# A change to a kernel

A Trainium2 kernel in raw Bass. Each change is traced through the code before it is run; then its result is given, and at the end why.

## The inputs

From the reference program:

~~~python
kernel_name = 'mk_flamingo_gated_d2_seqx_r8_46d71f'
~~~

The reference program's inputs, by name, type and shape:

~~~text
x: float32 [8, 100, 256]
ctx_512: float32 [8, 1444, 64]
g_xattn: float32 [2]
g_ffn: float32 [2]
L0_xattn_Wq: float32 [256, 256]
L0_xattn_Wkv_expand: float32 [512, 64]
L0_xattn_Wout: float32 [256, 256]
L0_ffn_router_w: float32 [8, 256]
L0_ffn_gate_up_proj: float32 [8, 256, 1024]
L0_ffn_down_proj: float32 [8, 512, 256]
L0_ffn_shared_gate_w: float32 [256, 512]
L0_ffn_shared_up_w: float32 [256, 512]
L0_ffn_shared_down_w: float32 [512, 256]
L1_xattn_Wq: float32 [2048, 256]
L1_xattn_w_kc_q: float32 [16, 128, 192]
L1_xattn_w_kc_kv: float32 [16, 128, 64]
L1_xattn_W_qr: float32 [16, 192, 64]
L1_xattn_W_kr: float32 [16, 64, 64]
L1_xattn_Wo: float32 [256, 2048]
L1_ffn_ln1_w: float32 [256]
L1_ffn_ln2_w: float32 [256]
L1_ffn_Wq: float32 [256, 4096]
L1_ffn_Wk: float32 [256, 512]
L1_ffn_Wv: float32 [256, 512]
L1_ffn_Wo: float32 [4096, 256]
L1_ffn_Wr: float32 [256, 32]
L1_ffn_expert_bias: float32 [32]
L1_ffn_Wg: float32 [32, 256, 128]
L1_ffn_Wu: float32 [32, 256, 128]
L1_ffn_Wd: float32 [32, 128, 256]
L1_ffn_Wsg: float32 [256, 128]
L1_ffn_Wsu: float32 [256, 128]
L1_ffn_Wsd: float32 [128, 256]
~~~

## The kernel

This version passes the check below. Parts that the changes do not touch are left out, as marked.

~~~python
import concourse.bass as bass
from concourse import mybir
from contextlib import ExitStack
fp32 = mybir.dt.float32
fp32r = mybir.dt.float32r
bf16 = mybir.dt.bfloat16
u32 = mybir.dt.uint32
ALU = mybir.AluOpType
ACT = mybir.ActivationFunctionType
AX = mybir.AxisListType
def flamingo(nc, a, out, scratch, sorted_x, sorted_y):
    P = 128
    B, S, D = a["ctx_T"].shape[0], a["rope_q"].shape[2], a["xT"].shape[0]
    T = B * S
    NC = D // P
    HALF = T // 2
    HB = B // 2
# ... lines 18 to 35 left out
    SEG = [(0, 482), (482, 482), (964, SK - 964)]
# ... lines 37 to 46 left out
    with ctx:
        def sb(name, shape, dt=fp32, stack=ctx):
            return stack.enter_context(nc.sbuf_tensor(name, shape, dt))
        def sem(name):
            return ctx.enter_context(nc.semaphore(name))
        xT = sb("xT", [P, NC, T])
        hT = sb("hT", [P, NC, T])
        xc = sb("xc", [P, NC, T])
        sq = sb("sq", [P, NC, T])
        rstd = sb("rstd", [P, T])
        ident = sb("ident", [P, P])
        identb = sb("identb", [P, P], bf16)
        mean_w = sb("mean_w", [P, P])
        causal = sb("causal", [S, S], bf16)
        hmask = sb("hmask", [P, HPC])
        gates = sb("gates", [P, 4])
# ... lines 63 to 68 stand in the diff
        below0 = sb("below0", [S, E0, E0])
        tiles0 = sb("tiles0", [S, NT, E0])
        sooner = sb("sooner", [S, S], bf16)
        onesb = sb("onesb", [S, S], bf16)
        zerof = sb("zerof", [P, D])
        rwT = sb("rwT", [P, NC, E0])
        wr = sb("wr", [P, NC, E1])
        ebias = sb("ebias", [S, E1])
        PS = ctx.enter_context(nc.psum_tensor("PS", [P, 8, 512], fp32))
# ... lines 78 to 88 left out
        att0 = dict(D=sb("d0", [S, 3, HPC, S], stack=st), P=sb("p0", [S, 2, HPC, S], stack=st),
                    T=sb("pt0", [S, 2, HPC, S], stack=st), mx=sb("mx0", [S, 2, HPC], stack=st),
# ... lines 91 to 152 left out
        kvs = rstd[0:KP, 0:KT * DC].rearrange("p (t d) -> p t d", d=DC)
# ... lines 154 to 178 left out
        accp = [t.rearrange("p (g n) -> p g n", g=2) for t in (xc[0:KP, 0], hT[0:KP, 1])]
        accd = xc[0:KP, 1].rearrange("p (g n) -> p g n", g=2)
        craw, crec, csum = sq[:, 0, 0:GC], sq[:, 0, GC:2 * GC], sq[:, 1, 0:GC]
        cx = hT[:, 0].rearrange("p (j s) -> p j s", s=S)
# ... lines 183 to 185 left out
        h1 = sb("h1", [P, NC, T], stack=st)
        R = sb("R", [P, NC, T], stack=st)
# ... lines 188 to 200 left out
        o2 = sb("o2", [P, 2, HG, HB, S], stack=st2)
# ... lines 202 to 214 left out
        ws2 = sb("ws2", [S, B], stack=st)
        wi2 = sb("wi2", [S, B], stack=st)
        rT2 = sb("rT2", [E1, T], stack=st)
        moe1 = moe_memory("e1", st)
        st.close()
        stage = sem("stage")
# ... lines 221 to 228 stand in the diff
        RTR = ("lg", "lge", "top", "sig", "wt", "t", "te", "st", "x")
        ro0 = {k: sem(f"ro0_{k}") for k in ("lg", "lge", "top", "sig", "x", "oh", "rk", "pos", "eid", "tt", "tok")}
        ro2 = {k: sem(f"ro2_{k}") for k in RTR}
        ms0 = {k: sem(f"m0_{k}") for k in ("wgu", "wdn", "wsh", "sc", "xt", "xe", "gu", "sg", "am", "at", "ae", "y", "ye",
                                           "sgu", "ssg", "sam", "sd", "cb", "res", "zero")}
        ms0["ld"], ms0["st"] = ([sem(f"m0_{k}{i}") for i in range(4)] for k in ("ld", "st"))
        ms0["back"] = [sem(f"m0_back{i}") for i in range(2)]
        ms1 = {k: sem(f"m1_{k}") for k in ("gu", "sg", "act", "aw", "ah", "al", "d", "whi", "wlo", "hh", "hl")}
        ms1["ld"] = [sem(f"m1_ld{i}") for i in range(4)]
        xa = {k: sem(f"xa_{k}") for k in ("rope", "f", "fe", "fd", "qh", "qhe", "qb", "rp", "rr", "qp",
                                          "qlo", "qhi", "qst")}
# ... lines 240 to 248 stand in the diff
            eng.drain().then_inc(stage, 1)
            eng.wait_ge(stage, turn * ENG)
        ST_N0, ST_PROJ0, ST_ATT0, ST_OUT0, ST_N1, ST_MOE0, ST_N2 = range(1, 8)
# ... lines 252 to 259 stand in the diff
        UNITS = (0, 0, 0, 0, 2, 4, 6, 8, 11, 14, 16, 18, 21, 24, 27, 30, 31, 33, 36, 39, 39, 39, 39, 39, 39)
        ADDS = (1, 1, 2, None, 3, 4, 5, None, 6, 7, 8, None)
        def key_rows(t):
            return KP if t < KT - 1 else KL
        def slots_before_rows(b):
            return NU + 1 + (0 if b == 0 else NU + 1 + (b - 1) * (NU + 2))
# ... lines 266 to 273 left out
        def unit2(v):
            x, k, i = v // HG, v % HG // 4, v % 4
            return x, k, x % 2 * HB + i
        def query_bank(n):
            return 4 + n if n < 4 else 4 + n % 2
        def half(h):
            return slice(h * HALF, (h + 1) * HALF)
        def toks(b):
            return slice(b * S, (b + 1) * S)
        @block.sync
        def _(sp):
            for c in range(NC):
                sp.dma_start(xT[:, c, :], a["xT"].rearrange("(c p) t -> c p t", p=P)[c]).then_inc(ld_x, 16)
# ... lines 287 to 291 left out
            sp.dma_start(graw[:, 0:2], a["g_xattn"].rearrange("(o n) -> o n", o=1).to_broadcast([P, 2])).then_inc(ld_small, 16)
            sp.dma_start(graw[:, 2:4], a["g_ffn"].rearrange("(o n) -> o n", o=1).to_broadcast([P, 2])).then_inc(ld_small, 16)
            with nc.allow_non_contiguous_dma(reason="two weights a partition"):
                for n, w in enumerate(("L1_ffn_ln1_w", "L1_ffn_ln2_w")):
                    sp.dma_start(ln_w[:, n, :], a[w].rearrange("(c p) -> p c", p=P)).then_inc(ld_small, 16)
            sp.dma_start(wr[:], a["L1_ffn_Wr"].rearrange("(c p) e -> p c e", p=P)).then_inc(ld_small, 16)
            sp.dma_start(ebias[:], a["L1_ffn_expert_bias"].rearrange("(o n) -> o n", o=1).to_broadcast([S, E1])).then_inc(ld_small, 16)
            gu0 = a["L0_ffn_gate_up_proj"].rearrange("e (c p) n -> e p c n", p=P)
            dn0 = a["L0_ffn_down_proj"].rearrange("e (j p) n -> e p j n", p=P)
            sp.wait_ge(made, 13)
            sp.dma_start(sorted_x.rearrange("(n p) d -> p n d", p=P), zerof[:, None, :].to_broadcast([P, NT, D])).then_inc(ms0["zero"], 16)
# ... lines 303 to 306 left out
            def route_store(ro, rT, dst, E):
                sp.wait_ge(ro["te"], 2)
                sp.dma_start(dst, rT[:, :]).then_inc(ro["st"], 16)
# ... lines 310 to 324 left out
            for w, src in ((wsg, "L0_ffn_shared_gate_w"), (wsu, "L0_ffn_shared_up_w"), (wsd, "L0_ffn_shared_down_w")):
                sp.dma_start(w[:], a[src].rearrange("(c p) n -> p c n", p=P)).then_inc(ms0["wsh"], 16)
# ... lines 327 to 368 left out
            for tab, src in ((kcosT, "rope_kcosT"), (ksinT, "rope_ksinT"), (kcosN, "rope_kcosN"), (ksinN, "rope_ksinN")):
                sp.dma_start(tab[:], a[src]).then_inc(xb["tab"], 16)
# ... lines 371 to 393 left out
            sp.dma_start(wk2[:], a["L1_ffn_Wk"].rearrange("(c p) n -> p c n", p=P)).then_inc(fs["ldk"], 16)
            sp.dma_start(wv2[:], a["L1_ffn_Wv"].rearrange("(c p) n -> p c n", p=P)).then_inc(fs["ldk"], 16)
            for n in range(2):
                sp.dma_start(rope2[:, n, :], a["rope_f"][n]).then_inc(fs["ldk"], 16)
# ... lines 398 to 419 left out
            def load_routing(v, j):
                sp.dma_start(m1["wb"][:, j, :], scratch[bass.ds(v + E0, 1), :].to_broadcast([P, T])).then_inc(ms1["ld"][j], 16)
# ... lines 422 to 446 left out
        def _(pool):
# ... lines 448 to 455 left out
            pool.iota(steps0[:], pattern=[[P, CEIL]], base=0, channel_multiplier=0,
                      allow_small_or_imprecise_dtypes=True).then_inc(made, 1)
            pool.iota(tiles0[:], pattern=[[1, NT], [0, E0]], base=0, channel_multiplier=0,
                      allow_small_or_imprecise_dtypes=True).then_inc(made, 1)
            pool.memset(below0[:], 1.0).then_inc(made, 1)
            pool.memset(sooner[:], 1.0).then_inc(made, 1)
            pool.memset(onesb[:], 1.0).then_inc(made, 1)
            pool.memset(zerof[:], 0.0).then_inc(made, 1)
            pool.wait_ge(made, 13)
            pool.affine_select(out=ident[:], in_=ident[:], compare_op=ALU.not_equal, fill=1.0, base=0,
                               pattern=[[-1, P]], channel_multiplier=1).then_inc(made, 1)
            pool.affine_select(out=causal[:], in_=causal[:], compare_op=ALU.is_ge, fill=MASKED, base=0,
                               pattern=[[-1, S]], channel_multiplier=1).then_inc(made, 1)
            pool.affine_select(out=hmask[:], in_=hmask[:], compare_op=ALU.is_ge, fill=0.0, base=0,
                               pattern=[[-HD0, HPC]], channel_multiplier=1).then_inc(made, 1)
            pool.affine_select(out=below0[:], in_=below0[:], compare_op=ALU.is_ge, fill=0.0, base=-1,
                               pattern=[[1, E0], [-1, E0]], channel_multiplier=0).then_inc(made, 1)
            pool.affine_select(out=sooner[:], in_=sooner[:], compare_op=ALU.is_ge, fill=0.0, base=-1,
                               pattern=[[1, S]], channel_multiplier=-1).then_inc(made, 1)
            pool.wait_ge(made, 18)
            pool.affine_select(out=hmask[:], in_=hmask[:], compare_op=ALU.is_ge, fill=0.0, base=HD0 - 1,
                               pattern=[[HD0, HPC]], channel_multiplier=-1).then_inc(made, 1)
            pool.tensor_copy(identb[:], ident[:]).then_inc(made, 1)
            for t in range(ST_N0, ST_ATT0):
                end_stage(pool, t)
            def normalise(m, n0, u):
                pool.wait_ge(at["rec"], n0 + u + 1)
                if u >= 2:
                    pool.wait_ge(at["t"], n0 + u - 1)
                pool.tensor_tensor(m["P"][:, u % 2], m["D"][:, u % 3],
                                   m["sm"][:, u % 3, :, None].to_broadcast([S, HPC, S]), ALU.mult).then_inc(at["norm"], 1)
            def expand_keys(u):
# ... lines 488 to 490 left out
                pool.tensor_tensor(kx[:, u % 4], k0T[:, c, None, toks(b)].to_broadcast([P, HPC, S]),
                                   hmask[:, :, None].to_broadcast([P, HPC, S]), ALU.mult).then_inc(p0["kx"], 1)
# ... lines 493 to 512 left out
            def low_weights(m, ms, v, slot, first):
# ... lines 514 to 516 left out
                pool.tensor_tensor(m["wl"][:, slot], m["wf"][:, slot], m["wh"][:, slot].bitcast(fp32),
                                   ALU.subtract).then_inc(ms["wlo"], 1)
# ... lines 519 to 526 left out
            for b in range(B):
                pool.indirect_dma_start(back[:, b, :], None, sorted_y, bass.IndirectOffsetOnAxis(ap=pos[:, b:b + 1], axis=0),
                                        bounds_check=NT * P - 1).then_inc(ms0["back"][b // HB], 16)
            for t in range(ST_MOE0, ST_XA):
                end_stage(pool, t)
            def rotate_turned(b, n):
                g, k = n // 3, n % 3
                cols = slice(SEG[g][0], SEG[g][0] + SEG[g][1])
                if k == 0:
# ... lines 536 to 538 left out
                    pool.tensor_tensor(ksw1[:, cols], ksw1[:, cols], ksinT[:, cols], ALU.mult).then_inc(xb["rot"], 1)
                elif k == 1:
                    pool.tensor_tensor(krt[:, cols], krt[:, cols], kcosT[:, cols], ALU.mult).then_inc(xb["rot"], 1)
                else:
                    pool.wait_ge(xb["rot"], 9 * b + 3 * g + 2)
                    pool.tensor_tensor(krt[:, cols], krt[:, cols], ksw1[:, cols], ALU.add).then_inc(xb["rot"], 1)
            def rotate_values(b, k):
                kv = kvn[:, b % 2]
                if k == 0:
                    pool.wait_ge(xb["tab"], 64)
                    pool.wait_ge(xb["ldn"], 32 * (b + 1))
                    pool.tensor_tensor(kvs, kvs, ksinN[:], ALU.mult).then_inc(xb["nrot"], 1)
                elif k == 1:
                    pool.tensor_tensor(kv, kv, kcosN[:], ALU.mult).then_inc(xb["nrot"], 1)
                else:
                    pool.wait_ge(xb["nrot"], 3 * b + 2)
                    pool.tensor_tensor(kv, kv, kvs, ALU.add).then_inc(xb["nrot"], 1)
            for u in range(2 * H1):
# ... lines 557 to 559 left out
                pool.tensor_tensor(rr[:, u % 2, 0], rp[:, u % 2, 0], rp[:, u % 2, 1], ALU.subtract).then_inc(xa["rr"], 1)
                pool.tensor_tensor(rr[:, u % 2, 1], rp[:, u % 2, 2], rp[:, u % 2, 3], ALU.add).then_inc(xa["rr"], 1)
# ... lines 562 to 573 left out
            def add_probabilities(b, s):
                n, t, i = b * SP_ + s, s % KT, b * 2 + s // KT
                if t == 0 or ADDS[t] is None:
# ... lines 577 to 579 left out
                if t == 1:
                    if i >= 2:
                        pool.wait_ge(xb["ad"], 3 * i - 3)
                    pool.tensor_tensor(acc, prob[:, (n - 1) % RING], prob[:, n % RING], ALU.add).then_inc(xb["ap"], 1)
                else:
                    pool.wait_ge(xb["ap"], 8 * i + ADDS[t] - 1)
                    pool.tensor_tensor(acc, acc, prob[:, n % RING], ALU.add).then_inc(xb["ap"], 1)
# ... lines 587 to 599 left out
            for t in range(ST_N3, ST_F):
                end_stage(pool, t)
            def add_queries(n):
                pool.wait_ge(fs["qs"], n + 1)
                q = q2[:, n // HG % 2, n % HG]
                pool.tensor_tensor(q, q, qt[:, n % 2], ALU.add).then_inc(fs["qa"], 1)
            def normalise2(v):
# ... lines 607 to 609 left out
                pool.tensor_tensor(p2[:, v % 2], d2[:, v % 3], sm2[:, v % 3, :, None].to_broadcast([S, 4, S]),
                                   ALU.mult).then_inc(at["norm"], 1)
# ... lines 612 to 618 left out
            end_stage(pool, ST_F)
            end_stage(pool, ST_R1)
# ... lines 621 to 624 left out
                    low_weights(moe1, ms1, it * 4 + j, j, first)
            low1(0, True, begin=1)
            with pool.Fori(1, E1 // 4) as it:
                low1(it, False)
            low_weights(moe1, ms1, E1, 0, False)
            end_stage(pool, ST_MOE1)
# ... lines 631 to 650 stand in the diff
                for h in range(2):
                    act.wait_ge(p0["q"], c * 2 + h + 1)
                    act.activation(q0T[:, c, half(h)], PS[:, c * 2 + h, 0:HALF], ACT.Copy).then_inc(p0["qe"], 1)
            for b in range(0, B, 2):
                act.wait_ge(p0["v"], b // 2 + 1)
                act.activation(v0[:, b:b + 2, :], PS[0:S, b // 2, :].rearrange("p (b n) -> p b n", b=2),
                               ACT.Copy)
            end_stage(act, ST_PROJ0)
            def exps(m, n0, u, scale):
                act.wait_ge(at["sub"], n0 + u + 1)
                act.activation(m["D"][:, u % 3], m["D"][:, u % 3], ACT.Exp, scale=scale).then_inc(at["exp"], 1)
            def keep_transposed(m, n0, u):
                act.wait_ge(at["t"], n0 + u + 1)
                if u >= 2:
                    act.wait_ge(at["pv"], n0 + u - 1)
                act.activation(m["T"][:, u % 2].rearrange("p (k h) s -> p k (h s)", k=2), PS[0:S, 4:6, 0:4 * S],
                               ACT.Copy).then_inc(at["pte"], 1)
            def keep0(u):
                act.wait_ge(at["pv"], u + 1)
                act.activation(o0T[:, u % NC, toks(u // NC)], PS[:, 6 + u % 2, 0:S], ACT.Copy).then_inc(at["pve"], 1)
# ... lines 671 to 679 left out
            norm("n1", None)
# ... lines 681 to 684 left out
            for b in range(B):
                act.wait_ge(ro0["tt"], b // 2 + 1)
                act.activation(htok[:, b, :], PS[0:S, 4 + b // 2, (b % 2) * D:(b % 2 + 1) * D], ACT.Copy,
                               scale=sg0[:, b:b + 1]).then_inc(ro0["tok"], 1)
            def shared_gate(n, bank):
# ... lines 690 to 692 left out
                act.activation(ssg[:, n % 2], PS[:, bank, 0:HALF], ACT.Silu).then_inc(ms0["ssg"], 1)
# ... lines 694 to 753 left out
            for s in range(2 * H1 + 3):
# ... lines 755 to 760 left out
                if u >= 0:
                    act.wait_ge(xa["qp"], u + 1)
                    dst = qs[:, (u % 2) * HB:(u % 2) * HB + HB, u // 2, :]
                    act.activation(dst[0:DC], PS[0:DC, 6 + u % 2, 0:HALF].rearrange("p (b s) -> p b s", s=S), ACT.Copy).then_inc(xa["qhi"], 1)
# ... lines 765 to 774 left out
            def high_queries(b):
# ... lines 776 to 779 left out
                act.activation(qm2[:, b % 2], qs[0:DC + 2, b].rearrange("p h s -> p (h s)"), ACT.Copy,
                               scale=keep[:, 0:1]).then_inc(xb["q2"], 1)
            def probabilities(b, s):
                n, k = b * SP_ + s, key_rows(s % KT)
                act.wait_ge(xb["s"], n + 1)
                if n >= RING:
# ... lines 786 to 788 left out
                    if ADDS[t] is None:
# ... lines 790 to 807 left out
            for b in range(B + 1):
                for s in range(SP_ if b < B else 8):
# ... lines 810 to 819 left out
                        probabilities(b, s)
                    if s == 2 and more:
                        high_keys(b + 1, 0)
                        high_queries(b + 1)
                        high_keys(b + 1, 1)
# ... lines 825 to 833 stand in the diff
                if n >= 4:
                    act.wait_ge(fs["ka"], n - 3)
                for lo, hi in ((slice(0, H), slice(H, P)), (slice(H, P), slice(0, H))):
                    act.activation(ksw[lo, n % 4], PS[hi, n, 0:HALF], ACT.Copy).then_inc(fs["kw"], 1)
            for b in range(B):
                act.wait_ge(fs["v"], b + 1)
                act.activation(v2[:, b, :], PS[0:S, b, :], ACT.Copy).then_inc(fs["ve"], 1)
            def swap_queries(n):
# ... lines 842 to 844 left out
                bank = query_bank(n)
                act.activation(qsw[0:H, n % 2], PS[H:P, bank, 0:HALF], ACT.Copy).then_inc(fs["qw"], 1)
                act.activation(qsw[H:P, n % 2], PS[0:H, bank, 0:HALF], ACT.Copy).then_inc(fs["qw"], 1)
            def exps2(v):
                act.wait_ge(at["sub"], U0 + v + 1)
                act.activation(d2[:, v % 3], d2[:, v % 3], ACT.Exp, scale=SCALE1).then_inc(at["exp"], 1)
# ... lines 851 to 855 left out
            def keep_values2(v):
# ... lines 857 to 860 left out
                act.activation(o2[:, x % 2, 4 * k:4 * k + 4, b % HB, :], PS[:, 3, 0:4 * S].rearrange("p (h s) -> p h s", s=S),
# ... lines 862 to 873 left out
            end_stage(act, ST_F)
            norm("r1", R)
            end_stage(act, ST_R1)
            act.activation(moe1["hh"][:], h1[:], ACT.Copy).then_inc(ms1["hh"], 1)
# ... lines 878 to 881 left out
            for h in range(2):
                act.wait_ge(ro2["t"], h + 1)
                act.activation(rT2[:, half(h)], PS[0:E1, 2 + h, 0:HALF], ACT.Copy).then_inc(ro2["te"], 1)
# ... lines 885 to 889 left out
                if k == 0:
                    high_act(moe1, ms1, 2 * E1 - 1, 7, False)
                gate(moe1, ms1, 2 * E1 + k, k, False)
                high_act(moe1, ms1, 2 * E1 + k, k, False, "act")
            end_stage(act, ST_MOE1)
# ... lines 895 to 919 stand in the diff
            for c in range(NC):
                for h in range(2):
                    dve.wait_ge(p0["k"], c * 2 + h + 1)
                    dve.tensor_copy(k0T[:, c, half(h)], PS[:, 4 + c * 2 + h, 0:HALF])
            end_stage(dve, ST_PROJ0)
            def shift(m, n0, u):
                banks = PS[0:S, 2 * (u % 2):2 * (u % 2) + 2, 0:4 * S].rearrange("p k (h s) -> p k h s", h=4)
                dve.wait_ge(at["s"], n0 + u + 1)
                dve.tensor_reduce(m["mx"][:, u % 2].rearrange("p (k h) -> p k h", k=2), banks, AX.X, ALU.max).then_inc(at["mx"], 1)
                dve.wait_ge(at["mx"], n0 + u + 1)
                if u >= 3:
                    dve.wait_ge(at["norm"], n0 + u - 2)
                dve.tensor_tensor(m["D"][:, u % 3].rearrange("p (k h) s -> p k h s", k=2), banks,
                                  m["mx"][:, u % 2].rearrange("p (k h) -> p k h", k=2)[:, :, :, None].to_broadcast([S, 2, 4, S]),
                                  ALU.subtract).then_inc(at["sub"], 1)
            def inverse_sum(m, n0, u):
                dve.wait_ge(at["exp"], n0 + u + 1)
                dve.tensor_reduce(m["mx"][:, u % 2], m["D"][:, u % 3], AX.X, ALU.add).then_inc(at["sum"], 1)
                dve.wait_ge(at["sum"], n0 + u + 1)
                dve.reciprocal(m["sm"][:, u % 3], m["mx"][:, u % 2]).then_inc(at["rec"], 1)
            def softmax_units(m, n0, count):
                for s in range(count + 1):
                    if s >= 1:
                        inverse_sum(m, n0, s - 1)
                    if s < count:
                        shift(m, n0, s)
            softmax_units(att0, 0, B * NC)
            end_stage(dve, ST_ATT0)
            def residual(done, base, gcol):
                for c in range(NC):
                    for h in range(2):
                        if done is not None:
                            dve.wait_ge(done, c * 2 + h + 1)
                        dve.scalar_tensor_tensor(xT[:, c, half(h)], PS[:, base + 2 * c + h, 0:HALF], gates[:, gcol:gcol + 1],
                                                 xT[:, c, half(h)], ALU.mult, ALU.add)
# ... lines 955 to 957 left out
            norm("n1", xT, hT)
# ... lines 959 to 971 left out
            dve.tensor_tensor(rt0[:], ixf0[:, :, None].to_broadcast([S, B, E0]),
                              iota0[:, None, :].to_broadcast([S, B, E0]), ALU.is_equal).then_inc(ro["oh"], 1)
# ... lines 974 to 976 left out
            dve.tensor_tensor(over0[:], count[:, :, None].to_broadcast([S, E0, CEIL]),
                              steps0[:, None, :].to_broadcast([S, E0, CEIL]), ALU.is_gt).then_inc(ro["x"], 1)
            dve.wait_ge(ro["x"], B + 2)
            dve.tensor_reduce(til0[:], over0[:], AX.X, ALU.add).then_inc(ro["x"], 1)
            dve.wait_ge(ro["x"], B + 3)
            dve.tensor_tensor(pre0[:], til0[:, None, :].to_broadcast([S, E0, E0]), below0[:], ALU.mult).then_inc(ro["x"], 1)
            dve.wait_ge(ro["x"], B + 4)
            dve.tensor_reduce(off0[:], pre0[:], AX.X, ALU.add).then_inc(ro["x"], 1)
            dve.wait_ge(ro["x"], B + 5)
            dve.scalar_tensor_tensor(base0[:], off0[:, None, :].to_broadcast([S, B, E0]), float(P), rank, ALU.mult, ALU.add).then_inc(ro["x"], 1)
            dve.wait_ge(ro["x"], B + 6)
            dve.tensor_tensor(own0[:], base0[:], rt0[:], ALU.mult).then_inc(ro["x"], 1)
            dve.wait_ge(ro["x"], B + 7)
            dve.tensor_reduce(posf[:], own0[:], AX.X, ALU.add).then_inc(ro["x"], 1)
            dve.wait_ge(ro["x"], B + 8)
            dve.tensor_copy(pos[:], posf[:]).then_inc(ro["pos"], 1)
            dve.tensor_tensor(end0[:], off0[:], til0[:], ALU.add).then_inc(ro["x"], 1)
            dve.wait_ge(ro["x"], B + 9)
            dve.tensor_tensor(past0[:], end0[:, None, :].to_broadcast([S, NT, E0]), tiles0[:], ALU.is_le).then_inc(ro["x"], 1)
            dve.wait_ge(ro["x"], B + 10)
            dve.tensor_reduce(eidf[:], past0[:], AX.X, ALU.add).then_inc(ro["x"], 1)
            dve.wait_ge(ro["x"], B + 11)
            dve.tensor_scalar(eid[:], eidf[:], float(E0 - 1), None, ALU.min).then_inc(ro["eid"], 1)
            def shared_product(n, bank):
                dve.wait_ge(ms0["ssg"], n + 1)
                if n >= 4:
                    dve.wait_ge(ms0["sd"], n - 3)
                dve.tensor_tensor(sact[:, n % 4], ssg[:, n % 2], PS[:, bank, 0:HALF], ALU.mult).then_inc(ms0["sam"], 1)
            def tile_product(i):
# ... lines 1006 to 1008 left out
                dve.tensor_tensor(actt[:, i % 2], sgt[:, i % 2], PS[:, 4 * (i % 2) + 1, 0:I0], ALU.mult).then_inc(ms0["am"], 1)
# ... lines 1010 to 1014 left out
            def moe_residual(h, bank, ready, count):
                dve.wait_ge(ready, count)
                for c in range(NC):
                    dve.scalar_tensor_tensor(xT[:, c, half(h)], PS[:, bank + c, 0:HALF], gates[:, 2:3], xT[:, c, half(h)],
                                             ALU.mult, ALU.add).then_inc(ms0["res"], 1)
# ... lines 1020 to 1037 left out
            def product(m, ms, n, k, first, slot=None, q=None):
# ... lines 1039 to 1041 left out
                if slot is None:
                    dve.tensor_tensor(m["act"][:, k % 4], m["sg"][:, k % 2], PS[:, 2 * (k % 2) + 1, 0:HALF], ALU.mult).then_inc(ms["act"], 1)
                else:
                    dve.tensor_tensor(m["aw"][:, k % 2], m["sg"][:, k % 2], PS[:, 2 * (k % 2) + 1, 0:HALF], ALU.mult).then_inc(ms["act"], 1)
                    dve.wait_ge(ms["act"], n + 1)
                    dve.tensor_tensor(m["act"][:, k % 4], m["aw"][:, k % 2], m["wb"][:, slot, half(q)], ALU.mult).then_inc(ms["aw"], 1)
            def low_act(m, ms, n, k):
                dve.wait_ge(ms["ah"], n + 1)
                dve.tensor_tensor(m["al"][:, k % 4], m["act"][:, k % 4], m["ah"][:, k % 4].bitcast(fp32),
                                  ALU.subtract).then_inc(ms["al"], 1)
# ... lines 1052 to 1065 left out
            for u in range(2 * H1 + 2):
                if u < 2 * H1:
# ... lines 1068 to 1074 left out
                    dve.tensor_tensor(o[0], lo, cosl, ALU.mult).then_inc(xa["rp"], 1)
                    dve.tensor_tensor(o[1], hi, sinl, ALU.mult).then_inc(xa["rp"], 1)
                    dve.tensor_tensor(o[2], hi, cosh, ALU.mult).then_inc(xa["rp"], 1)
                    dve.tensor_tensor(o[3], lo, sinh, ALU.mult).then_inc(xa["rp"], 1)
                w = u - 2
                if w >= 0:
                    dve.wait_ge(xa["qlo"], w + 1)
                    dst = qs[:, (w % 2) * HB:(w % 2) * HB + HB, w // 2, :]
                    dve.tensor_tensor(dst[DC:P], PS[DC:P, 6 + w % 2, 0:HALF].rearrange("p (b s) -> p b s", s=S),
                                      qlo[DC:P, w % 2].bitcast(fp32).rearrange("p (b s) -> p b s", s=S),
                                      ALU.subtract).then_inc(xa["qst"], 1)
            end_stage(dve, ST_XA)
            slot, freed = iter(range(1 << 20)), iter(range(1, 1 << 20))
            def low_keys(b, g):
                cols = slice(SEG[g][0], SEG[g][0] + SEG[g][1])
                dve.wait_ge(xb["kth"], 3 * b + g + 1)
                dve.tensor_tensor(kl2[0:DC, b % 2, cols], krt[0:DC, cols], kth[0:DC, b % 2, cols].bitcast(fp32),
                                  ALU.subtract).then_inc(xb["kl"], 1)
# ... lines 1093 to 1100 left out
            def maxima_rows(b):
# ... lines 1102 to 1107 left out
                dve.tensor_tensor(nml[:], PS[0:MT, 4 + k % 3, 0:P], nmh[:].bitcast(fp32), ALU.subtract).then_inc(xb["free"], 1)
                next(freed)
            def add_probabilities(i, s):
                if s == 8:
                    n = i * KT + 7
                    dve.wait_ge(xb["ex"], n + 1)
                    dve.tensor_tensor(accd, prob[:, (n - 4) % RING], prob[:, n % RING], ALU.add).then_inc(xb["ad"], 1)
                elif s == 0:
# ... lines 1116 to 1118 left out
                    dve.tensor_tensor(accd[0:KL], accd[0:KL], prob[0:KL, n % RING], ALU.add).then_inc(xb["ad"], 1)
                else:
                    dve.wait_ge(xb["ap"], 8 * i + 8)
                    dve.wait_ge(xb["ad"], 3 * i + 2)
                    dve.tensor_tensor(accd, accd, accp[i % 2], ALU.add).then_inc(xb["ad"], 1)
            def inverse_sums(i, j):
                dve.wait_ge(xb["sums"], i + 1)
                dve.reciprocal(crec[:, j * S:(j + 1) * S], csum[:, j * S:(j + 1) * S]).then_inc(xb["inv"], 1)
            def normalise_context(i):
                dve.wait_ge(xb["inv"], 4 * i + 4)
                dve.wait_ge(xb["raw"], i + 1)
                dve.tensor_tensor(cx[:, 4 * (i % 2):4 * (i % 2) + 4], craw.rearrange("p (j s) -> p j s", s=S),
                                  crec.rearrange("p (j s) -> p j s", s=S), ALU.mult).then_inc(xb["cx"], 1)
            def latent_residual(b):
                k = next(slot)
                dve.wait_ge(xb["fill"], k + 1)
                for c in range(NC):
                    dst = xT[:, c, toks(b)]
                    last = dve.scalar_tensor_tensor(dst, PS[:, 4 + k % 3, c * S:(c + 1) * S], gates[:, 1:2], dst, ALU.mult, ALU.add)
# ... lines 1138 to 1146 left out
            for b in range(B + 1):
                for s in range(SP_ if b < B else 15):
# ... lines 1149 to 1168 left out
                        negative_maxima(b + 1, k)
                        maxima_rows(b + 1)
                    if s >= 20:
                        inverse_sums(2 * b, s - 20)
                    if s == 23:
                        normalise_context(2 * b)
# ... lines 1175 to 1185 stand in the diff
                k_ = kr[:, n // 2, half(n % 2)].rearrange("p (b s) -> p b s", s=S)
# ... lines 1187 to 1195 stand in the diff
                dve.tensor_tensor(q2[:, n // HG % 2, n % HG].rearrange("p (b s) -> p b s", s=S),
                                  PS[:, query_bank(n), 0:HALF].rearrange("p (b s) -> p b s", s=S), cq, ALU.mult).then_inc(fs["qc"], 1)
                if n >= 2:
                    dve.wait_ge(fs["qa"], n - 1)
                dve.tensor_tensor(qt[:, n % 2].rearrange("p (b s) -> p b s", s=S), qsw[:, n % 2].rearrange("p (b s) -> p b s", s=S),
                                  sn, ALU.mult).then_inc(fs["qs"], 1)
            def shift2(v):
                bank = PS[0:S, v % 2, 0:4 * S].rearrange("p (h s) -> p h s", s=S)
                dve.wait_ge(at["s"], U0 + v + 1)
                dve.tensor_reduce(mx2[:, v % 2], bank, AX.X, ALU.max).then_inc(at["mx"], 1)
                dve.wait_ge(at["mx"], U0 + v + 1)
                if v >= 3:
                    dve.wait_ge(at["norm"], U0 + v - 2)
                dve.tensor_tensor(d2[:, v % 3], bank, mx2[:, v % 2, :, None].to_broadcast([S, 4, S]),
                                  ALU.subtract).then_inc(at["sub"], 1)
            def inverse_sum2(v):
                dve.wait_ge(at["exp"], U0 + v + 1)
                dve.tensor_reduce(su2[:, v % 3], d2[:, v % 3], AX.X, ALU.add).then_inc(at["sum"], 1)
                dve.wait_ge(at["sum"], U0 + v + 1)
                dve.reciprocal(sm2[:, v % 3], su2[:, v % 3]).then_inc(at["rec"], 1)
            def add_outputs(x, c):
                dve.wait_ge(fs["o"], 2 * x + c + 1)
                r = R[:, c, half(x % 2)]
                dve.tensor_tensor(r, r, PS[:, 6 + c, 0:HALF], ALU.add).then_inc(fs["oa"], 1)
# ... lines 1220 to 1230 left out
            end_stage(dve, ST_F)
            norm("r1", R, h1, 1)
            end_stage(dve, ST_R1)
            dve.wait_ge(ms1["hh"], 1)
            dve.tensor_tensor(moe1["hl"][:], h1[:], moe1["hh"][:].bitcast(fp32), ALU.subtract).then_inc(ms1["hl"], 1)
            ro = ro2
            dve.wait_ge(ro["sig"], 1)
            dve.tensor_tensor(lg2[:], sc2[:], ebias[:, None, :].to_broadcast([S, B, E1]), ALU.add).then_inc(ro["lge"], 1)
# ... lines 1239 to 1245 left out
            dve.tensor_scalar(wf2[:], rp2[:], 3e38, None, ALU.is_equal).then_inc(ro["x"], 1)
            dve.wait_ge(ro["x"], B + 1)
            dve.tensor_tensor(wf2[:], wf2[:], sc2[:], ALU.mult).then_inc(ro["x"], 1)
            dve.wait_ge(ro["x"], B + 2)
            dve.tensor_reduce(ws2[:], wf2[:], AX.X, ALU.add).then_inc(ro["x"], 1)
            dve.wait_ge(ro["x"], B + 3)
# ... lines 1252 to 1257 stand in the diff
            with dve.Fori(1, E1 // 4) as it:
                slices(moe1, ms1, it * 4, 4, False, True)
            slices(moe1, ms1, E1, 1, False, False)
            low_act(moe1, ms1, 2 * E1 + 1, 1)
            end_stage(dve, ST_MOE1)
# ... lines 1263 to 1271 stand in the diff
        def _(pe):
# ... lines 1273 to 1290 stand in the diff
            for c in range(NC):
                for h in range(2):
                    for i in range(NC):
                        last = mm(PS[:, c * 2 + h, 0:HALF], wq0T[:, i, c * P:(c + 1) * P], hT[:, i, half(h)],
                                  start=(i == 0), stop=(i == NC - 1))
                    last.then_inc(p0["q"], 1)
            for c in range(NC):
                for h in range(2):
                    mm(PS[:, 4 + c * 2 + h, 0:HALF], wkv0T[:, c * P:(c + 1) * P], c0T[:, half(h)],
                       start=True, stop=True).then_inc(p0["k"], 1)
            for b in range(0, B, 2):
                pe.wait_ge(p0["qe"], b // 2 + 1)
                for i in range(2):
                    last = mm(PS[0:S, b // 2, i * D:(i + 1) * D], c0T[:, toks(b + i)], wkv0T[:, D:2 * D], start=True, stop=True)
                last.then_inc(p0["v"], 1)
            end_stage(pe, ST_PROJ0)
            def transpose_unit(m, n0, u):
                pe.wait_ge(at["norm"], n0 + u + 1)
                if u >= 1:
                    pe.wait_ge(at["pte"], n0 + u)
                for h in range(HPC):
                    last = pe.transpose(PS[0:S, 4 + h // 4, (h % 4) * S:(h % 4 + 1) * S], m["P"][:, u % 2, h, :], ident[0:S, 0:S])
                last.then_inc(at["t"], 1)
            def scores0(u):
# ... lines 1315 to 1318 left out
                for k in range(2):
                    bank = PS[0:S, 2 * (u % 2) + k, 0:4 * S]
                    mm(bank.rearrange("p (h s) -> p h s", s=S), identb[0:S, 0:S], causal[:, None, :].to_broadcast([S, 4, S]), start=True, stop=False)
                    last = mm(bank, q0T[:, c, toks(b)], kx[:, u % 4, 4 * k:4 * k + 4, :].rearrange("p h s -> p (h s)"),
# ... lines 1323 to 1341 left out
            for c in range(NC):
                for h in range(2):
                    for i in range(NC):
                        last = mm(PS[:, c * 2 + h, 0:HALF], wo0T[:, i, c * P:(c + 1) * P], o0T[:, i, half(h)],
# ... lines 1346 to 1348 left out
            norm("n1", xT)
            end_stage(pe, ST_N1)
            def route(ro, tokens, w, E, wt):
                for b in range(B):
                    for c in range(NC):
                        last = mm(PS[0:S, 0, b * E:(b + 1) * E], tokens[:, c, toks(b)], w[:, c, :], start=(c == 0), stop=(c == NC - 1))
                last.then_inc(ro["lg"], 1)
                pe.wait_ge(ro["wt"], 1)
                for h in range(2):
                    for j in range(HB):
                        last = pe.transpose(PS[0:E, 2 + h, j * S:(j + 1) * S], wt[:, h * HB + j, :], ident[0:S, 0:S])
# ... lines 1360 to 1385 left out
            def shared_down(n, bank, stop=True):
# ... lines 1387 to 1390 left out
                last.then_inc(ms0["sd"], 1)
# ... lines 1392 to 1422 left out
            def combine(h, bank, first):
                pe.wait_ge(ms0["back"][h], 16 * HB)
# ... lines 1425 to 1562 left out
            def queries_keys(b, u):
# ... lines 1564 to 1571 left out
                bank = PS[:, next_slot((xb["free"], next(freed))), 0:SEG[g][1]]
                mm(bank, qs[:, b].rearrange("p h s -> p (h s)")[:, cols], kth[:, b % 2, keys], start=True, stop=False)
                mm(bank, qm2[:, b % 2, cols], kl2[:, b % 2, keys], start=False, stop=True).then_inc(xb["fill"], 1)
            def maxima_turned(b):
                k = next_slot((xb["free"], next(freed)))
                pe.wait_ge(xb["nmx"], b + 1)
                pe.transpose(PS[0:MT, k, 0:P], nmx[:], ident[:]).then_inc(xb["fill"], 1)
# ... lines 1579 to 1621 left out
            for b in range(B + 1):
                for s in range(SP_ if b < B else 15):
# ... lines 1624 to 1632 left out
                        values((n - 8) // 6)
                    if s == 6 and b >= 1:
                        probability_sums(2 * b - 1)
                    if s == KT + 4:
                        probability_sums(2 * b)
                    if s == 14 and b >= 1:
# ... lines 1639 to 1647 stand in the diff
                for c in range(NC):
# ... lines 1649 to 1655 stand in the diff
            def queries2(n):
                g = n // (2 * HG)
                if n % (2 * HG) == 0:
                    pe.wait_ge(fs["ldq"], 16 * max(g + 1, 2))
                if n < 4:
                    pe.wait_ge(fs["ve"], query_bank(n) + 1)
                else:
                    pe.wait_ge(fs["qc"], max(m for m in range(n) if query_bank(m) == query_bank(n)) + 1)
                for c in range(NC):
                    last_ = mm(PS[:, query_bank(n), 0:HALF], wq2[:, g % 2, c, (n % HG) * P:(n % HG + 1) * P], h1[:, c, half(n // HG % 2)],
                               start=(c == 0), stop=(c == NC - 1))
                last_.then_inc(fs["q"], 1)
            def scores2(v):
                x, k, b = unit2(v)
                if v == 0:
                    pe.wait_ge(fs["ve"], B)
                if v % HG == 0:
                    pe.wait_ge(fs["ka"], x + 1)
# ... lines 1674 to 1677 left out
                mm(PS[0:S, v % 2, 0:4 * S].rearrange("p (h s) -> p h s", s=S), identb[0:S, 0:S],
                   causal[:, None, :].to_broadcast([S, 4, S]), start=True, stop=False)
                for j in range(4):
                    last_ = mm(PS[0:S, v % 2, j * S:(j + 1) * S], q2[:, x % 2, 4 * k + j, b % HB * S:(b % HB + 1) * S],
                               kr[:, x // 2, toks(b)], start=False, stop=(j == 3))
                last_.then_inc(at["s"], 1)
            def turn2(v):
                pe.wait_ge(at["norm"], U0 + v + 1)
                if v >= 1:
                    pe.wait_ge(at["pte"], U0 + v)
                for j in range(4):
                    last_ = pe.transpose(PS[0:S, 2, j * S:(j + 1) * S], p2[:, v % 2, j, :], ident[0:S, 0:S])
# ... lines 1690 to 1726 left out
            end_stage(pe, ST_F)
# ... lines 1728 to 1747 left out
    B, S, D = inputs["x"].shape
# ... lines 1749 to 1752 left out
    H1, P = inputs["L1_xattn_w_kc_q"].shape[0:2]
# ... lines 1754 to 1800 left out
~~~

## The check

Each version is built for the chip and then run in the instruction-level simulator with its race detector on. The run must end, and the outputs must be finite and agree with the reference within bounds. A version can fail by a data race, a semaphore race, a deadlock, NaN or inf, wrong values, a read of memory that it has not written, or a refusal by the build. The simulator fills memory that was never written with NaN and refuses most reads of bytes that still belong to an earlier tile.

## Change 1, to the kernel above

~~~diff
--- before.py
+++ after.py
@@ -63,6 +63,10 @@
         graw = sb("graw", [P, 4])
         zerob = sb("zerob", [P, HALF], bf16)
         epsc = sb("epsc", [P, 1])
+        nsd = sb("nsd", [S, 2, B])
+        nrs = sb("nrs", [S, 2, B])
+        nms = sb("nms", [S, 2, B])
+        warm = sb("warm", [P, 8])
         ln_w = sb("ln_w", [P, 2, NC])
         iota0 = sb("iota0", [S, E0])
         steps0 = sb("steps0", [S, CEIL])
@@ -221,8 +225,9 @@
         ld_x, ld_in, ld_small = sem("ld_x"), sem("ld_in"), sem("ld_small")
         made = sem("made")
         gate_s = sem("gate_s")
-        NORMS = ("n0", "n1", "n2", "n3", "r0", "r1")
-        ns = {k: sem(f"norm_{k}") for k in ("mean", "xc", "sq", "var", "sd", "rs")}
+        SQUARES = ("n0", "n1", "n2", "n3", "r1")
+        ROOTS = ("n0", "n1", "n2", "n3", "r0", "r1")
+        ns = {k: sem(f"norm_{k}") for k in ("mean", "xc", "sq", "var", "ms", "sd", "rs", "bc")}
         p0 = {k: sem(f"l0_{k}") for k in ("q", "qe", "k", "v", "kx", "o", "vz")}
         ATT = ("s", "mx", "sub", "exp", "sum", "rec", "norm", "t", "pte", "pv", "pve")
         at = {k: sem(f"att_{k}") for k in ATT}
@@ -240,9 +245,9 @@
         xl = {k: [sem(f"xa_{k}{i}") for i in range(2)] for k in ("ldf", "ldq")}
         xb = {k: sem(f"xb_{k}") for k in ("tab", "ldt", "ldn", "rot", "nrot", "z", "one", "kth", "kl", "q2", "fill", "free",
                                           "nmx", "nmh", "qm", "s", "ex", "ap", "ad", "pv", "raw", "sums", "inv", "cx")}
-        fs = {k: sem(f"f_{k}") for k in ("ldk", "k", "kw", "kc", "ka", "v", "ve", "m",
+        fs = {k: sem(f"f_{k}") for k in ("ldk", "k", "kw", "kc", "ka", "v", "ve",
                                          "ldq", "ldo", "q", "qw", "qc", "qs", "qa", "o", "oa")}
-        fin, done, stored = sem("fin"), sem("done"), sem("stored")
+        done, stored = sem("done"), sem("stored")
         block = ctx.enter_context(nc.Block())
         ENG = 5
         def end_stage(eng, turn):
@@ -252,8 +257,7 @@
         NA = H1 // HI
         ST_XA, ST_XB = ST_N2 + 1, ST_N2 + 2
         ST_N3 = ST_XB + 1
-        ST_R0 = ST_N3 + 1
-        ST_F, ST_R1 = ST_R0 + 1, ST_R0 + 2
+        ST_F, ST_R1 = ST_N3 + 1, ST_N3 + 2
         ST_RT1, ST_MOE1, ST_STORE = ST_R1 + 1, ST_R1 + 2, ST_R1 + 3
         SP_ = 2 * KT
         NU = 3 * MT
@@ -631,20 +635,30 @@
             end_stage(pool, ST_STORE)
         @block.scalar
         def _(act):
+            act.wait_ge(made, 20)
             act.wait_ge(ld_small, 96)
             act.activation(gates[:], graw[:], ACT.Tanh).then_inc(gate_s, 1)
-            def norm(t, src):
-                s, n = ns, 2 * NORMS.index(t)
+            def roots(t, src):
+                r, w = 2 * ROOTS.index(t), int(t == "r0")
                 for h in range(2):
                     if src is None:
-                        act.wait_ge(s["xc"], n + h + 1)
+                        act.wait_ge(ns["var"], 2 * SQUARES.index(t) + h + 1)
+                        inp = PS[0:S, 2 + h, 0:HB]
+                    else:
+                        act.wait_ge(ns["ms"], 2)
+                        inp = src[:, h * HB:(h + 1) * HB]
+                    act.activation(nsd[:, w, h * HB:(h + 1) * HB], inp, ACT.Sqrt, bias=epsc[0:S, 0:1]).then_inc(ns["sd"], 1)
+            def norm(t, src):
+                n = 2 * SQUARES.index(t)
+                act.activation(warm[:, n:n + 1] if n < 8 else warm[:, 1:2], epsc[:, 0:1], ACT.Sqrt)
+                for h in range(2):
+                    if src is None:
+                        act.wait_ge(ns["xc"], n + h + 1)
                         inp = xc
                     else:
                         inp = src
-                    act.activation(sq[:, :, half(h)], inp[:, :, half(h)], ACT.Square).then_inc(s["sq"], 1)
-                for h in range(2):
-                    act.wait_ge(s["var"], n + h + 1)
-                    act.activation(rstd[:, half(h)], PS[:, 2 + h, 0:HALF], ACT.Sqrt, bias=epsc[:, 0:1]).then_inc(s["sd"], 1)
+                    act.activation(sq[:, :, half(h)], inp[:, :, half(h)], ACT.Square).then_inc(ns["sq"], 1)
+                roots(t, None)
             norm("n0", None)
             end_stage(act, ST_N0)
             for c in range(NC):
@@ -825,9 +839,8 @@
                         high_keys(b + 1, 2)
             end_stage(act, ST_XB)
             norm("n3", None)
+            roots("r0", nms[:, 1])
             end_stage(act, ST_N3)
-            norm("r0", hT)
-            end_stage(act, ST_R0)
             H = P // 2
             for n in range(2 * G2):
                 act.wait_ge(fs["k"], n + 1)
@@ -895,25 +908,36 @@
             end_stage(act, ST_STORE)
         @block.vector
         def _(dve):
+            def centre(t, src):
+                for h in range(2):
+                    dve.wait_ge(ns["mean"], 2 * ROOTS.index(t) + h + 1)
+                    dve.tensor_tensor(xc[:, :, half(h)], src[:, :, half(h)],
+                                      PS[:, h, None, 0:HALF].to_broadcast([P, NC, HALF]), ALU.subtract).then_inc(ns["xc"], 1)
+            def inverse_roots(t):
+                r, w = 2 * ROOTS.index(t), int(t == "r0")
+                for h in range(2):
+                    dve.wait_ge(ns["sd"], r + h + 1)
+                    dve.reciprocal(nrs[:, w, h * HB:(h + 1) * HB], nsd[:, w, h * HB:(h + 1) * HB]).then_inc(ns["rs"], 1)
+            def scale(t, src, dst, w=None):
+                r, bank = 2 * ROOTS.index(t), 6 if t == "r0" else 4
+                for h in range(2):
+                    dve.wait_ge(ns["bc"], r + h + 1)
+                    if w is None:
+                        last = dve.tensor_tensor(dst[:, :, half(h)], src[:, :, half(h)],
+                                                 PS[:, bank + h, None, 0:HALF].to_broadcast([P, NC, HALF]), ALU.mult)
+                        if t == "n3":
+                            last.then_inc(ns["ms"], 1)
+                    else:
+                        if t == "r0":
+                            dve.wait_ge(ns["ms"], 3 + h)
+                        for c in range(NC):
+                            dve.scalar_tensor_tensor(dst[:, c, half(h)], src[:, c, half(h)], ln_w[:, w, c:c + 1],
+                                                     PS[:, bank + h, 0:HALF], ALU.mult, ALU.mult)
             def norm(t, src, dst, w=None):
-                s, n = ns, 2 * NORMS.index(t)
                 if w is None:
-                    for h in range(2):
-                        dve.wait_ge(s["mean"], n + h + 1)
-                        dve.tensor_tensor(xc[:, :, half(h)], src[:, :, half(h)],
-                                          PS[:, h, None, 0:HALF].to_broadcast([P, NC, HALF]), ALU.subtract).then_inc(s["xc"], 1)
-                inp = xc if w is None else src
-                for h in range(2):
-                    dve.wait_ge(s["sd"], n + h + 1)
-                    dve.reciprocal(sq[:, 0, half(h)], rstd[:, half(h)]).then_inc(s["rs"], 1)
-                    dve.wait_ge(s["rs"], n + h + 1)
-                    if w is None:
-                        dve.tensor_tensor(dst[:, :, half(h)], inp[:, :, half(h)],
-                                          sq[:, 0:1, half(h)].to_broadcast([P, NC, HALF]), ALU.mult)
-                    else:
-                        for c in range(NC):
-                            dve.scalar_tensor_tensor(dst[:, c, half(h)], inp[:, c, half(h)], ln_w[:, w, c:c + 1],
-                                                     sq[:, 0, half(h)], ALU.mult, ALU.mult)
+                    centre(t, src)
+                inverse_roots(t)
+                scale(t, xc if w is None else src, dst, w)
             dve.wait_ge(ld_x, 16 * NC)
             norm("n0", xT, hT)
             end_stage(dve, ST_N0)
@@ -1175,11 +1199,17 @@
                     if s in (8, KT + 8) and b < B:
                         add_probabilities(2 * b + s // KT, 8)
             end_stage(dve, ST_XB)
-            norm("n3", xT, hT)
+            centre("n3", xT)
+            inverse_roots("n3")
+            dve.wait_ge(ns["rs"], 2 * ROOTS.index("n3") + 2)
+            dve.tensor_tensor(nms[:, 0].rearrange("p (h b) -> p h b", h=2), PS[0:S, 2:4, 0:HB],
+                              nrs[:, 0].rearrange("p (h b) -> p h b", h=2), ALU.mult).then_inc(ns["ms"], 1)
+            dve.wait_ge(ns["ms"], 1)
+            dve.tensor_tensor(nms[:, 1], nms[:, 0], nrs[:, 0], ALU.mult).then_inc(ns["ms"], 1)
+            inverse_roots("r0")
+            scale("n3", xc, R)
+            scale("r0", R, h1, 0)
             end_stage(dve, ST_N3)
-            norm("r0", hT, h1, 0)
-            dve.tensor_copy(R[:], hT[:])
-            end_stage(dve, ST_R0)
             dve.wait_ge(fs["ldk"], 64)
             cq, sn = (rope2[:, n, None, :].to_broadcast([P, HB, S]) for n in range(2))
             for n in range(2 * G2):
@@ -1187,9 +1217,8 @@
                 w_, t_ = (t[:, n % 4].rearrange("p (b s) -> p b s", s=S) for t in (ksw, tk))
                 dve.wait_ge(fs["kw"], 2 * n + 2)
                 dve.tensor_tensor(t_, PS[:, n, 0:HALF].rearrange("p (b s) -> p b s", s=S), cq, ALU.mult).then_inc(fs["kc"], 1)
-                dve.tensor_tensor(w_, w_, sn, ALU.mult).then_inc(fs["m"], 1)
-                dve.wait_ge(fs["kc"], n + 1)
-                dve.wait_ge(fs["m"], n + 1)
+                dve.tensor_tensor(w_, w_, sn, ALU.mult).then_inc(fs["kc"], 1)
+                dve.wait_ge(fs["kc"], 2 * n + 2)
                 dve.tensor_tensor(k_, t_, w_, ALU.add).then_inc(fs["ka"], 1)
             def rotate_queries(n):
                 dve.wait_ge(fs["qw"], 2 * n + 2)
@@ -1252,6 +1281,8 @@
             dve.reciprocal(wi2[:], ws2[:]).then_inc(ro["x"], 1)
             dve.wait_ge(ro["x"], B + 4)
             dve.tensor_tensor(wn2[:], wf2[:], wi2[:, :, None].to_broadcast([S, B, E1]), ALU.mult).then_inc(ro["wt"], 1)
+            for c in range(NC):
+                dve.scalar_tensor_tensor(xT[:, c], R[:, c], gates[:, 3:4], xT[:, c], ALU.mult, ALU.add)
             end_stage(dve, ST_RT1)
             dve.wait_ge(ms1["ld"][0], 64)
             slices(moe1, ms1, 0, 4, True, True)
@@ -1263,9 +1294,7 @@
             for c in range(NC):
                 for h in range(2):
                     n = 2 * c + h
-                    dve.tensor_tensor(R[:, c, half(h)], R[:, c, half(h)], PS[:, 4 + n, 0:HALF], ALU.add).then_inc(fin, 1)
-                    dve.wait_ge(fin, n + 1)
-                    dve.scalar_tensor_tensor(xT[:, c, half(h)], R[:, c, half(h)], gates[:, 3:4], xT[:, c, half(h)],
+                    dve.scalar_tensor_tensor(xT[:, c, half(h)], PS[:, 4 + n, 0:HALF], gates[:, 3:4], xT[:, c, half(h)],
                                              ALU.mult, ALU.add).then_inc(done, 1)
             end_stage(dve, ST_STORE)
         @block.tensor
@@ -1273,18 +1302,30 @@
             mm = pe.matmul
             pe.wait_ge(made, 20)
             pe.wait_ge(ld_x, 16 * NC)
+            def spread(t):
+                r, w, bank = 2 * ROOTS.index(t), int(t == "r0"), 6 if t == "r0" else 4
+                for h in range(2):
+                    pe.wait_ge(ns["rs"], r + h + 1)
+                    for i in range(HB):
+                        b = h * HB + i
+                        last = mm(PS[:, bank + h, i * S:(i + 1) * S], nrs[:, w, b:b + 1].to_broadcast([S, P]), ident[0:S, 0:S],
+                                  start=True, stop=True)
+                    last.then_inc(ns["bc"], 1)
             def norm(t, src):
-                s, n = ns, 2 * NORMS.index(t)
+                n = 2 * SQUARES.index(t)
                 if src is not None:
                     for h in range(2):
                         for c in range(NC):
                             last = mm(PS[:, h, 0:HALF], mean_w[:], src[:, c, half(h)], start=(c == 0), stop=(c == NC - 1))
-                        last.then_inc(s["mean"], 1)
+                        last.then_inc(ns["mean"], 1)
                 for h in range(2):
-                    pe.wait_ge(s["sq"], n + h + 1)
-                    for c in range(NC):
-                        last = mm(PS[:, 2 + h, 0:HALF], mean_w[:], sq[:, c, half(h)], start=(c == 0), stop=(c == NC - 1))
-                    last.then_inc(s["var"], 1)
+                    pe.wait_ge(ns["sq"], n + h + 1)
+                    for i in range(HB):
+                        for c in range(NC):
+                            last = mm(PS[0:S, 2 + h, i:i + 1], sq[:, c, toks(h * HB + i)], mean_w[:, 0:1],
+                                      start=(c == 0), stop=(c == NC - 1))
+                    last.then_inc(ns["var"], 1)
+                spread(t)
             norm("n0", xT)
             end_stage(pe, ST_N0)
             pe.wait_ge(ld_in, 80)
@@ -1639,9 +1680,8 @@
                         project(b - 1)
             end_stage(pe, ST_XB)
             norm("n3", xT)
+            spread("r0")
             end_stage(pe, ST_N3)
-            norm("r0", None)
-            end_stage(pe, ST_R0)
             pe.wait_ge(fs["ldk"], 64)
             for n in range(2 * G2):
                 g, q = n // 2, n % 2
@@ -1649,7 +1689,7 @@
                     last = mm(PS[:, n, 0:HALF], wk2[:, c, g * P:(g + 1) * P], h1[:, c, half(q)], start=(c == 0), stop=(c == NC - 1))
                 last.then_inc(fs["k"], 1)
             for b in range(B):
-                pe.wait_ge(fs["kc"], b + 1)
+                pe.wait_ge(fs["kc"], 2 * b + 1)
                 for c in range(NC):
                     last = mm(PS[0:S, b, :], h1[:, c, toks(b)], wv2[:, c, :], start=(c == 0), stop=(c == NC - 1))
                 last.then_inc(fs["v"], 1)
~~~

### Trace

1. Hunks in order.
 - Allocations: `nsd`, `nrs`, `nms` of [S, 2, B] and `warm` of [P, 8].
 - Semaphores: `SQUARES` and `ROOTS` replace `NORMS`. `ns` gains `ms` and `bc`; `fs["m"]` and `fin` go.
 - Stages: `ST_R0` goes and later stages shift by one.
 - ACT: `made` wait, `roots`, `norm` with a `warm` write; the r0 stage folds into N3.
 - DVE: `centre`, `inverse_roots`, `scale`; N3 writes `nms`, `R`, `h1`; `kc` is raised twice per trip; `xT` takes `R` in RT1; the final add shortens.
 - PE: `spread` into banks 4, 5 (6, 7 for r0); variance as columns in banks 2, 3; `kc` wait becomes `2 * b + 1`.

2. Space and semaphores. The new tiles need 3·2·B·4 + 32 bytes a partition, 224 with B = 8 (v0 fills four banks two at a time, and keys and values use banks 0 to 7). The total cannot be formed. Two semaphores go and two come, so their number is unchanged.

3. Counts over the norms. `sq` and `var` follow SQUARES: n0 reaches 1, 2; n1 3, 4; n3 7, 8; r1 has n = 8 and reaches 9, 10. r0 raises neither, matching its absence. `sd`, `rs`, `bc` follow ROOTS: n3 gives 7, 8; r0 9, 10; r1 11, 12. `mean` and `xc` are raised only by n0 to n3, and both lists give these the same index, so `ns["xc"], n + h + 1` agrees with `2 * ROOTS.index(t) + h + 1`. Each of these semaphores is raised by one engine in queue order. No mismatch.

4. Variance matmul. `mm(PS[0:S, 2 + h, i:i + 1], sq[:, c, toks(h * HB + i)], mean_w[:, 0:1], ...)` has stationary [P, S], moving [P, 1] and output [S, 1]. For h = 1, i = 3 the token block is 7, inside half 1, which `sq` count n + 2 covers. Does the start of column i = 1 spoil column 0? The PSUM page says `first_mm` clears bits over the bank but not data, and both c steps of column 0 are finished by then. Column 0 keeps its sum.

5. ACT reads. `PS[0:S, 2 + h, 0:HB]` is read after `var` n + h + 1, raised by the last matmul of the half. PE may be writing bank 3 while ACT reads bank 2, which are different banks. `epsc` is the bias: is it ready? ACT now waits `made` 20. The printed Pool instructions give 6 before the first wait of 13, then 5 selects and 2 more, making 20; the other 7 raises are in left-out lines, where the `epsc` fill would stand. Since Pool itself waits 13 first, all of those precede 20. `warm` columns 0, 2, 4, 6, 1 lie within 8 and nobody reads them.

6. `inverse_roots` waits `sd` r + h + 1, then fills `nrs[:, w, h*HB:...]`. PE waits `rs` r + h + 1. `nrs[:, w, b:b+1].to_broadcast([S, P])` is a stationary [S, P] with column step 0, moving `ident[0:S, 0:S]`. Output row p, column s is the sum over k of nrs[k]·ident[k, s] = nrs[s]. Columns `i * S` with b = h·HB + i match the order of `half(h)`, and four blocks fill 0:HALF. Is step 0 legal? Outside DoubleRow, the tensor-engine page restricts the step only for fast weight load, within -1023 to 1024, and not for fp32. Nothing refuses it, though this operand form is new.

7. Same-engine hazard on `xc`: DVE writes it in `centre` and reads it in `scale`. The vector page says DRAIN alone does not make this safe. Is there a wait? `scale` waits `bc` r+h+1, raised after PE's `rs` wait, after `sd`, after `var`, after `sq`, after ACT's `xc` wait. The chain covers the same half. In r1 the source is `R`, written in ST_F and separated by `end_stage`, whose `eng.drain()` precedes the stage wait.

8. Banks 4, 5 in the norm stages. n0 is first; n1, n3 and r1 follow stage ends (OUT0, XB, F). ST_OUT0's lines are partly left out, as are the n2 calls, but N2 is numbered after MOE0. `scale` reads one PSUM operand and one SBUF tensor, legal on Vector. While DVE reads bank 4, PE can be writing bank 5, disjoint. No collision appears.

9. N3 in detail. DVE: centre; `rs` 7, 8; wait `rs` 8; `nms[:, 0]` = `PS[0:S, 2:4, 0:HB]`·nrs, `ms` 1. PE has finished banks 2, 3, and ACT has finished reading them, because `sd` 8 was awaited. Wait `ms` 1, then `nms[:, 1]`, `ms` 2. ACT's `roots("r0", nms[:, 1])` waits `ms` 2 and raises `sd` 9, 10 into `nsd[:, 1]`. DVE raises `rs` 9, 10. PE `spread("r0")` writes banks 6, 7 while DVE reads 4, 5 for `scale("n3", xc, R)`. That raises `ms` 3, 4, and `scale("r0", R, h1, 0)` waits `bc` 9, 10 and `ms` 3 + h. Every wait has an earlier producer and no cycle forms.

10. Algebra of r0: the mean of (xc·r)² is var·r², exactly `nms[:, 1]`; adding eps and taking root and reciprocal gives the old factor. The old code put n3's result in `hT` and copied it to `R`; it now lands in `R` directly. Does a later reader use `hT`? The printed later stages read `h1` and `R`; nothing printed reads `hT`.

11. `R` is written in N3 instead of R0. It shares stack `st` with `h1`, and ST_XB ends before it, so earlier users of those bytes are drained.

12. Stage totals: Pool loops `range(ST_N3, ST_F)`, now one trip, and the other three printed engines end N3 once. Sync's lines are left out. With five drains per turn, `turn * ENG` holds if it uses the same kind of range.

13. `kc`: trip n raises 2n+1 (the product from PSUM) and 2n+2 (the `w_` product). DVE waits 2n+2 before `k_`, so both inputs are complete. PE waits 2b+1 before overwriting bank b: b = 0 needs 1, b = 4 needs 9, b = 7 needs 15. Value 2b+1 is the PSUM product of trip b, and DVE had already waited `kw` 2b+2, so ACT's two reads are done. Both raises come from one FIFO engine, so different increments cannot meet the wait. Closed.

14. Final sum. In RT1 `xT[:, c] = R·g + xT`; later `xT += PS·g`. The sum equals the old (R + PS)·g + xT. `R`'s last writer is `add_outputs` in ST_F, and `xT`'s last writer is `latent_residual` in XB. The MOE1-stage read of `xT` follows stage drains. `done` is still raised once per n, and `fin` has no printed waiter left.

15. Removed uses: the norms no longer write `rstd` or the reciprocal in `sq`. `kvs` aliases `rstd` but is loaded under `ldn`. No printed reader wants the old norm value.

16. Weighing. No fault was found. The riskiest new access is DVE's read of banks 2, 3 in N3, closed by `dve.wait_ge(ns["rs"], 2 * ROOTS.index("n3") + 2)` behind the `sd` waits. What remains is the build's view of the step-0 stationary operand and the left-out lines. The forecast is a pass.

Verdict before the run: it passes the check (chance of passing: 88 in 100).

### Result

The version passed the check. It also gave the right result on a Trainium2 chip.

## Why change 1 passed

A near version failed with a data race:

~~~text
RaceCondition: Single-core race (core 0)
READ(R) without proper synchronization with prior op WRITE(R) which is DVE instruction #853, but this READ is only synchronized with DVE instructions through #851.
Prior Instruction I-5947 : DVE TensorTensor wait:S[norm_bc]>=7 out=[dt.float32@R_set:[[1600, 128], [800, 2], [1, 400]]] in=[dt.float32@xc_set:[[1600, 128], [800, 2], [1, 400]], dt.float32@PS_set+2048:[[4096, 128], [0, 2], [1, 400]]] op=AluOpType.mult 
[cut]
~~~

From that version to this one:

~~~diff
--- before.py
+++ after.py
@@ -924,7 +924,11 @@
                     dve.wait_ge(ns["bc"], r + h + 1)
                     if w is None:
-                        dve.tensor_tensor(dst[:, :, half(h)], src[:, :, half(h)],
-                                          PS[:, bank + h, None, 0:HALF].to_broadcast([P, NC, HALF]), ALU.mult)
+                        last = dve.tensor_tensor(dst[:, :, half(h)], src[:, :, half(h)],
+                                                 PS[:, bank + h, None, 0:HALF].to_broadcast([P, NC, HALF]), ALU.mult)
+                        if t == "n3":
+                            last.then_inc(ns["ms"], 1)
                     else:
+                        if t == "r0":
+                            dve.wait_ge(ns["ms"], 3 + h)
                         for c in range(NC):
                             dve.scalar_tensor_tensor(dst[:, c, half(h)], src[:, c, half(h)], ln_w[:, w, c:c + 1],
~~~

The easiest break is DVE's read of its own `R` in stage N3. `scale("n3", xc, R)` writes `R`, and `scale("r0", R, h1, 0)` reads it next on the same engine. The r0 wait on `bc` 9 does not cover that write. PE raises `bc` 9 after `rs` 9, and DVE raises `rs` 9 in `inverse_roots("r0")`, before it writes `R`.

`last.then_inc(ns["ms"], 1)` raises `ms` to 3 and 4, one per half, and `dve.wait_ge(ns["ms"], 3 + h)` holds each r0 half for it. Values 1 and 2 come from the two `nms` products, so 3 + h is exact.

The near version lacked both lines. Its message names write #853, waiting `norm_bc` >= 7 with output `R_set`: the n3 multiply of half 0 from bank 4. The read was synchronised only through #851, likely the first r0 reciprocal, which `bc` 9 vouches for. The reader's text is cut, but the r0 `scalar_tensor_tensor` on half 0 is the likely one.

The deciding rule is in the Trainium skill's VectorE page: the DRAIN after an op does not make a same-engine read after write safe, and a semaphore does. The message asks for that synchronization here even though the n3 multiply of half 1 stands between the write and the read. This version also gave the right result on the chip.

The trace in hindsight. Step 9 decided it: `scale("r0", R, h1, 0)` "waits `bc` 9, 10 and `ms` 3 + h". It states the wait without showing that `bc` 9 alone misses the `R` write, and step 16 ranks the read of banks 2 and 3 as riskier. Step 7 applied the same-engine rule to `xc` and found its round trip through ACT and PE.

One label is wrong: step 14 calls the final read of `xT` an MOE1-stage read, but it stands after `end_stage(dve, ST_MOE1)` and so belongs to the store stage. Its conclusion, that stage drains come first, holds. The pass settles step 6's doubt about the step-0 stationary operand, step 5's inferred seven raises of `made` in left-out lines, and step 12's assumption about Sync's stage ends. Step 8 on n2 and step 10 on `hT` also rested partly on left-out lines. Step 2 took B = 8 from bank use.

To carry over. When separate norms are fused into one stage, check each DVE read of a tile that DVE has just written: a wait that goes round through PE covers only what DVE had finished before it raised the semaphore that started that round.
